# A change to a kernel

A Trainium2 kernel in raw Bass. Each change is traced through the code before it is run; then its result is given, and at the end why.

## The inputs

From the reference program:

~~~python
kernel_name = 'mk_adaln_d2_jaxref_r8_de5c29'
~~~

The reference program's inputs, by name, type and shape:

~~~text
L0_attn_x: float32 [2, 1024, 128]
L0_attn_Wq: float32 [128, 128]
L0_attn_Wk: float32 [128, 128]
L0_attn_Wv: float32 [128, 128]
L0_attn_Wo: float32 [128, 128]
L0_ffn_gamma1: float32 [128]
L0_ffn_Wq: float32 [128, 128]
L0_ffn_bq: float32 [128]
L0_ffn_Wdown: float32 [128, 64]
L0_ffn_bdown: float32 [64]
L0_ffn_Wup: float32 [64, 256]
L0_ffn_bup: float32 [256]
L0_ffn_Wo: float32 [128, 128]
L0_ffn_bo: float32 [128]
L0_ffn_gamma2: float32 [128]
L0_ffn_Wg: float32 [128, 8]
L0_ffn_bg: float32 [8]
L0_ffn_We: float32 [8, 128, 128]
L0_c: float32 [2, 128]
L0_wmod: float32 [128, 768]
L1_attn_Wq: float32 [128, 128]
L1_attn_bq: float32 [128]
L1_attn_Wk: float32 [128, 128]
L1_attn_bk: float32 [128]
L1_attn_Wv: float32 [128, 128]
L1_attn_bv: float32 [128]
L1_attn_Wo: float32 [128, 128]
L1_attn_bo: float32 [128]
L1_attn_Wqs: float32 [3, 8]
L1_attn_bqs: float32 [3]
L1_attn_Wks: float32 [3, 8]
L1_attn_bks: float32 [3]
L1_attn_Wvs: float32 [3, 8]
L1_attn_bvs: float32 [3]
L1_attn_temp: float32 []
L1_ffn_Wg: float32 [4, 128, 4]
L1_ffn_bg: float32 [4, 4]
L1_ffn_W1: float32 [4, 128, 512]
L1_ffn_b1: float32 [4, 512]
L1_ffn_W2: float32 [4, 512, 128]
L1_ffn_b2: float32 [4, 128]
L1_c: float32 [2, 128]
L1_wmod: float32 [128, 768]
~~~

## The kernel

This version passes the check below. Parts that the changes do not touch are left out, as marked.

~~~python
from contextlib import ExitStack
import numpy as np
import concourse.bass as bass
from concourse import mybir
P = 128
B, S, D = 2, 1024, 128
H, HD = 16, 8
TB = S // P
T = B * TB
PAIRS = H // 2
U = B * PAIRS
RING = 4
L = 64
E0 = 8
E1, F1, R1 = 4, 512, 4
FC = F1 // P
G = 4
GT = T // G
BIG = 1e30
ALU = mybir.AluOpType
ACT = mybir.ActivationFunctionType
AX = mybir.AxisListType
# ... lines 23 to 25 left out
C_ID, C_HM, C_REP, C_TIE, C_MSK, C_BLK, C_IS, C_MQ, C_MS, C_R3, C_HC = \
    0, 128, 144, 272, 288, 296, 424, 680, 936, 1192, 1320
C_END = 1336
VPAD = 24
POOL_INIT = 1
NM_LAG = 5
AHEAD = (20, 24)
POOL_SCORES = [1, 5, 6, 8, 9, 11, 12, 14, 15]
POOL_VALUES = [0, 2, 4, 5, 7, 9, 10, 12, 13, 15]
# ... lines 35 to 48 left out
def build(nc, io, out):
    ctx = ExitStack()
    with ctx:
        def sb(name, shape, dt=F32):
            return ctx.enter_context(nc.sbuf_tensor(name, shape, dt))
        def sem(name):
            return ctx.enter_context(nc.semaphore(name))
        PS = ctx.enter_context(nc.psum_tensor("PS", [P, 8, 512], F32))
        X = sb("X", [P, T, D])
        HX = sb("HX", [P, T, D])
        XH = sb("XH", [P, T, D])
        hT = sb("hT", [P, T * P])
        CST = sb("CST", [P, C_END])
        IDB = sb("IDB", [P, P], BF16)
        ISB = sb("ISB", [P, 3, 2, P], BF16)
        ONES = sb("ONES", [1, P])
        STAT = sb("STAT", [P, T, 6])
        ST1, ST2, ST3, ST4 = (sb(f"ST{n}", [P, T]) for n in range(1, 5))
        IDF = CST[:, C_ID:C_ID + P]
        WN = hT[:, 0:8 * P].rearrange("p (n c) -> p n c", n=8)
        WT = sb("WT", [P, 8, P])
        EPS = sb("EPS", [P, 2])
        W3 = sb("W3", [P, 2, P])
        WR = sb("WR", [P, 2, P])
        WS5 = sb("WS5", [HD, 10])
        BD = sb("BD", [P, 2, P])
        BCOL = sb("BCOL", [P, 3])
        BS5 = sb("BS5", [1, 10])
        BSX = sb("BSX", [1, 2, P])
        BAB = sb("BAB", [P, 2])
        WS9 = sb("WS9", [3, HD + 1])
        WQB = sb("WQB", [P, H, HD])
        SVB = sb("SVB", [P, H])
        BO1 = sb("BO1", [1, P])
        TEMP = sb("TEMP", [P, 1])
        CT = sb("CT", [P, 2, B])
        SC = sb("SC", [P, 2, B])
        SC2 = sb("SC2", [P, 2, B])
        HXF = HX[:, :, :].rearrange("p t d -> p (t d)")
        SCB = HXF[:, 0:4 * P].rearrange("p (l b n) -> p l b n", l=2, b=B)
        MODC = sb("MODC", [P, 2, 4, B])
        MODR = sb("MODR", [P, 2, B, 4, D])
        SGN = HXF[:, 4 * P:8 * P].rearrange("p (l b n) -> p l b n", l=2, b=B)
        FW = sb("FW", [P, 3, P])
        WUP = sb("WUP", [L + 1, 2 * D])
        LT = sb("LT", [L + 1, T * P])
        FB = sb("FB", [1, 2, P])
        FCOL = sb("FCOL", [P, 3])
        WG0 = sb("WG0", [P, E0])
        BG0 = sb("BG0", [P, E0])
        WE = sb("WE", [P, E0, D])
        WG1 = sb("WG1", [P, R1 + 1, E1])
        WGC = sb("WGC", [P, E1])
# ... lines 102 to 106 left out
        GW = sb("GW", [P, T, E0])
# ... lines 108 to 110 left out
        QT = keep.enter_context(nc.sbuf_tensor("QT", [P, RING, S], BF16))
        KT = keep.enter_context(nc.sbuf_tensor("KT", [P, RING, S], BF16))
        VA = keep.enter_context(nc.sbuf_tensor("VA", [P, VPAD + T * 2 * P + 8], F32))
        ZERO = keep.enter_context(nc.sbuf_tensor("ZERO", [2 * HD, S], BF16))
        VV = VA[:, VPAD:VPAD + T * 2 * P].rearrange("p (t u c) -> p t u c", t=T, u=PAIRS)
        over = ExitStack()
        def att(name, shape, dt=F32):
            return over.enter_context(nc.sbuf_tensor(name, shape, dt))
        QP = att("QP", [P, 3, T * P], BF16)
        KP = att("KP", [P, 3, T * P], BF16)
        PB = att("PB", [P, 4, 2, 512])
        OT = att("OT", [P, 2, 512])
        CSV = att("CSV", [P, 3 * 1024])
        COS, SIN = CSV[:, 0:S], CSV[:, S:2 * S]
        SVP = CSV[0:H, :].bitcast(BF16).rearrange("p (k n) -> p k n", k=3)
        NMA = att("NMA", [P, 2, 2, TB])
        NMB = att("NMB", [P, 2, 2, TB])
        NM = att("NM", [P, 2, 2, TB])
        NMR = att("NMR", [P, 2, TB])
        NMP = att("NMP", [P, 2, 2, 3, TB], BF16)
        NMT = att("NMT", [48, 2, P], BF16)
        DC = att("DC", [P, B, P])
        DR = att("DR", [P, B, P])
        PBF = PB[:, :, :, :].rearrange("p a b c -> p (a b c)")
        WMOD = PBF[:, 0:12 * D].rearrange("p (l n) -> p l n", l=2)
        TA = PBF[:, 0:3 * 512].rearrange("p (r n) -> p r n", r=3)
        TC = PBF[:, 3 * 512:5 * 512].rearrange("p (r n) -> p r n", r=2)
        TR = PBF[:, 5 * 512:8 * 512].rearrange("p (r n) -> p r n", r=3)
        AS = HXF[:, 0:1024].rearrange("p (r n) -> p r n", r=2)
        PT = HXF[:, 1024:2048].rearrange("p (r n) -> p r n", r=2)
        DCM = HXF.rearrange("p (b c n) -> p b c n", b=B, c=TB)
        over.close()
        over = ExitStack()
        QF = over.enter_context(nc.sbuf_tensor("QF", [P, T, 3 * P], F32))
        PRA = over.enter_context(nc.sbuf_tensor("PRA", [P, 4096], F32))
        SCQ = over.enter_context(nc.sbuf_tensor("SCQ", [P, T * H * H], F32))
        SCM = over.enter_context(nc.sbuf_tensor("SCM", [P, T * H], F32))
        SCL = over.enter_context(nc.sbuf_tensor("SCL", [P, T * H], F32))
        PRD = PRA[:, :].rearrange("p (a h g d) -> p a h g d", a=2, h=H, g=H)
        PRP = hT[:, :].rearrange("p (h g d) -> p h g d", h=H, g=H)
        SCR = SCQ[:, :].rearrange("p (t h g) -> p t h g", t=T, h=H)
# ... lines 152 to 155 left out
        CTH, CTL = (sb(n, [P, T * P], F32R) for n in ("CTH", "CTL"))
        HMH, HML = (sb(n, [P, 2 * FC, 512], F32R) for n in ("HMH", "HML"))
        XF = XH[:, :, :].rearrange("p t d -> p (t d)")
        HMF = XF.rearrange("p (r n) -> p r n", r=FC)
        HF = HX[:, :, :].rearrange("p t d -> p (t d)")
        CWB = HF[:, 0:1024].rearrange("p (r n) -> p r n", r=2)
        YS = HF[:, 1024:2048].rearrange("p (r n) -> p r n", r=2)
        GWS = sb("GWS", [P, GT, 2 * E1], F32R)
        CWT = sb("CWT", [2 * E1, 512], F32R)
        SLW = sb("SLW", [2 * E1, E1, P], F32R)
        CMP, CEQ = (sb(n, [P, GT, E1, E1]) for n in ("CMP", "CEQ"))
        SELE, SELL = (sb(n, [P, GT, E1]) for n in ("SELE", "SELL"))
# ... lines 168 to 182 left out
        def to3(ap, n):
            return ap.unsqueeze(2).broadcast_to([ap.shape[0], ap.shape[1], n])
        sched = [schedule(True), schedule(False)]
        def group(g):
            return slice(512 * g, 512 * g + 512)
# ... lines 188 to 213 left out
        def part(l, i, k):
            g, x = tiles[l][i]
            return {"q": QP, "k": KP, "s": SVP}[x][:, k, group(g)]
        def temp(l, i, ring):
            g, x = tiles[l][i]
            return ring[0:H, i % 3, :] if x == "s" else ring[:, i % 3, :]
        def maxima_known(ng, q):
            v, rest = divmod(q + 1 - NM_LAG, ng)
            return v - 1 if rest == 0 and 0 < v <= U else None
# ... lines 223 to 233 left out
        small_dmas, later_dmas = [], []
        def small(dst, src):
            small_dmas.append((dst, src))
        def later(dst, src):
            later_dmas.append((dst, src))
        small(CST[:, :], io["consts"])
# ... lines 240 to 248 left out
        def row(ap):
            return ap.rearrange("(a n) -> a n", a=1)
        def col(ap):
            return ap.rearrange("(n a) -> n a", a=1)
# ... lines 253 to 277 left out
        NSMALL, NLATER = 16 * len(small_dmas), 16 * len(later_dmas)
        @block.sync
        def _(sp):
            sp.dma_start(X[:, :, :], io["L0_attn_x"].rearrange("b (t p) d -> p (b t) d", p=P)).then_inc(s["x_loaded"], 16)
            for dst, src in small_dmas:
                sp.dma_start(dst, src, allow_slow_non_contiguous=True).then_inc(s["small_loaded"], 16)
            sp.dma_start(CSV[:, 0:2 * S], io["rope"].rearrange("p a n -> p (a n)")).then_inc(s["rope_loaded"], 16)
            for dst, src in later_dmas:
                sp.dma_start(dst, src, allow_slow_non_contiguous=True).then_inc(s["later_loaded"], 16)
            sp.dma_start(WE[:, :, :], io["L0_ffn_We"].rearrange("e d f -> d e f")).then_inc(s["experts_loaded"], 16)
            sp.dma_start(W1[:, :, :], io["L1_ffn_W1"].rearrange("e h f -> h e f")).then_inc(s["experts_loaded"], 16)
            for e in range(E1):
                sp.dma_start(W2[:, e, :, :], io["L1_ffn_W2"][e].rearrange("(c p) h -> p c h", p=P)).then_inc(s["experts_loaded"], 16)
            for l in range(2):
                granules, chunks = sched[l]
                ng = len(granules)
                def operands(u):
# ... lines 295 to 299 left out
                    for c in range(6):
                        sp.dma_start(KT[c:P:8, r, :], KP[rows, (0, 1, 2, 0, 1, 0)[c], tok]).then_inc(ready, 16)
                        sp.dma_start(QT[c:P:8, r, :], QP[rows, (0, 0, 0, 1, 1, 2)[c], tok]).then_inc(ready, 16)
                    sp.dma_start(QT[7:P:8, r, :], ZERO[:, :]).then_inc(ready, 16)
                    if l == 1:
                        for a in range(2):
                            sp.dma_start(KT[64 * a + 6:64 * a + 23:8, r, :], SVP[2 * pair + a:2 * pair + a + 1, :, tok])\
                                .then_inc(ready, 16)
                def maxima(u):
                    sp.wait_ge(s[f"nm_copied{l}"], u + 1)
                    for a in range(2):
                        sp.dma_start(QT[64 * a + 39:64 * a + 56:8, u % RING, :].rearrange("k (i n) -> k i n", n=P),
                                     NMT[24 * a:24 * a + 24, u % 2, :]).then_inc(s[f"m_in_{u % 2}{l}"], 16)
                def results(u):
                    b, pair, moved = u // PAIRS, u % PAIRS, s[f"o_out_{u % 2}{l}"]
                    sp.wait_ge(s[f"o_copied{l}"], u + 1)
                    for e in range(2):
                        sp.dma_start(hT[16 * pair:16 * pair + 16, S * b + 512 * e:S * b + 512 * e + 512],
                                     OT[64 * e + 24:64 * e + 40, u % 2, :]).then_inc(moved, 16)
                    sp.dma_start(DC[16 * pair:16 * pair + 16, b, :],
                                 OT[8:P:32, u % 2, :].rearrange("x (i n) -> x i n", n=P)).then_inc(moved, 16)
# ... lines 321 to 339 left out
        def _(pe):
# ... lines 341 to 346 left out
            mm(PS[:, 2, 0:10], CST[0:HD, C_REP:C_REP + P], WS5[:, :], start=True, stop=True)
            mm(PS[:, 2, 16:16 + HD + 1], CST[0:3, C_R3:C_R3 + P], WS9[:, :], start=True, stop=True).then_inc(s["rep_ready"], 1)
            pe.wait_ge(s["bd_ready"], 1)
            for n in range(2):
# ... lines 351 to 366 left out
            def each(g):
                return g + 1
            def transpose_tokens(src, full, copied, after):
                sm, value = after
                for g in range(G):
                    pe.wait_ge(sm, value(g))
                    if g >= 2:
                        pe.wait_ge(copied, g - 1)
                    for t in range(GT):
                        last = tr(PS[:, g % 2, P * t:P * t + P], src(GT * g + t), IDF)
                    last.then_inc(full, 1)
            def project(l):
                weight = {"q": WT[:, 4 * l, :], "k": WT[:, 4 * l + 1, :], "v": WT[:, 4 * l + 2, :],
                          "qr": WR[:, 0, :], "kr": WR[:, 1, :], "a": W3[:, 0, :], "b": W3[:, 1, :]}
                for k, (g, x) in enumerate(order[l]):
# ... lines 382 to 391 left out
                    else:
                        last = mm(PS[:, bank, :], weight[x], hT[:, group(g)], start=True, stop=not (l and x == "k"))
                        if l and x == "k":
                            name, value = freed[l][g, "b"]
                            pe.wait_ge(s[name], value)
                            last = mm(PS[:, bank, :], WQB[:, :, :].rearrange("p h d -> p (h d)"), PT[:, g % 2, :], start=False, stop=True)
                    last.then_inc(s[f"proj_psum{l}"], 1)
                for g, x in order[l][-6:]:
                    name, value = freed[l][g, x]
                    pe.wait_ge(s[name], value)
            def attention(l):
                granules, chunks = sched[l]
                nch, ng = len(chunks), len(granules)
                tasks, at = small_tasks[l]
                def bank_of(task):
                    k = at[task]
                    if k >= 3:
                        before = tasks[k - 3]
                        if before[0] == "mx":
                            pe.wait_ge(s[f"mx_reduced{l}"], before[1] * nch + before[2] + 1)
                        else:
                            pe.wait_ge(s[f"nm_copied{l}"], before[1] + 1)
                    return (4, 5, 7)[k % 3]
                def max_pair(v, n):
                    r = v % RING
                    if n == 0:
                        pe.wait_ge(s[f"qk_in_{r}{l}"], 16 * (13, 15)[l] * (v // RING + 1))
                    i, c, _, w = chunks[n]
                    banks = [bank_of(("mx", v, n + a)) for a in range(2)]
                    diag = l == 0 and 512 * c + w == P * (i + 1)
                    last = [mm(PS[:, banks[a], 0:w], QT[64 * a:64 * a + 64, r, P * i:P * i + P],
                               KT[64 * a:64 * a + 64, r, 512 * c:512 * c + w], start=True, stop=not diag) for a in range(2)]
                    if diag:
                        for h in range(2):
                            last = [mm(PS[:, banks[a], w - P:w], ISB[64 * a:64 * a + 64, 0, h, :], ISB[64 * a:64 * a + 64, 1, h, :],
                                       start=False, stop=h == 1) for a in range(2)]
                    for ins in last:
                        ins.then_inc(s[f"mx_full{l}"], 1)
                def turn_maxima(v):
                    bank = bank_of(("nm", v))
                    pe.wait_ge(s[f"nm_split{l}"], v + 1)
                    tr(PS[0:48, bank, 0:P // 2].bitcast(BF16), NMP[:, v % 2, :, :, :].rearrange("p a k i -> p (a k i)"), IDB[:, :])\
                        .then_inc(s[f"nm_psum{l}"], 1)
                def scores(u, g):
                    half, j, q0 = granules[g]
                    r, n = u % RING, u * ng + g
                    if n >= 2:
                        pe.wait_ge(s[f"exp_done{l}"], n - 1)
                    diag = l == 0 and j >= 4 * half
                    last = [mm(PS[:, 2 * (n % 2) + a, q0:512], KT[64 * a:64 * a + 64, r, P * j:P * j + P],
                               QT[64 * a:64 * a + 64, r, 512 * half + q0:512 * half + 512], start=True, stop=not diag) for a in range(2)]
                    if diag:
                        for h in range(2):
                            last = [mm(PS[:, 2 * (n % 2) + a, q0:q0 + P], ISB[64 * a:64 * a + 64, 0, h, :],
                                       ISB[64 * a:64 * a + 64, 2, h, :], start=False, stop=h == 1) for a in range(2)]
                    last[1].then_inc(s[f"st_full{l}"], 1)
                def values(u, j):
                    b, pair = u // PAIRS, u % PAIRS
                    mine = [(g, half, q0) for g, (half, jj, q0) in enumerate(granules) if jj == j]
                    pe.wait_ge(s[f"exp_done{l}"], u * ng + mine[-1][0] + 1)
                    if j == 0 and u:
                        pe.wait_ge(s[f"o_copied{l}"], u)
                    at_v = VPAD + 2 * P * (TB * b + j) + 32 * pair
# ... lines 455 to 461 left out
                def maxima(q):
                    if q < U * ng:
                        max_pair(q // ng, 2 * (q % ng))
                def turns(q):
                    if maxima_known(ng, q) is not None:
                        turn_maxima(maxima_known(ng, q))
# ... lines 468 to 555 left out
            def product(o, wh, wl, xh, xl, start, stop):
                mm(o, wh, xl, start=start, stop=False)
                mm(o, wl, xh, start=False, stop=False)
                return mm(o, wh, xh, start=False, stop=stop)
            def up(x, g, e):
                tok = slice(512 * g, 512 * g + 512)
                for f in range(FC):
                    pe.wait_ge(s["g_gelu"], x * 16 + FC * e + f + 1)
                    product(PS[:, 2 + f, :], W1H[:, e, P * f:P * f + P], W1L[:, e, P * f:P * f + P],
                            CTH[:, tok], CTL[:, tok], True, True).then_inc(s["g_up"], 1)
            def down(x, e):
                pe.wait_ge(s["g_y_read"], x * E1 + e + 1)
                for f in range(FC):
                    pe.wait_ge(s["g_lo"], x * 16 + FC * e + f + 5)
                    n = (FC * e + f) % (2 * FC)
                    last = product(PS[:, 6 + e % 2, :], W2H[:, e, f, :], W2L[:, e, f, :], HMH[:, n, :], HML[:, n, :],
                                   f == 0, f == FC - 1)
                last.then_inc(s["g_y"], 1)
            def weights(x, e):
                if e == 0:
                    pe.wait_ge(s["g_cwr"], x + 1)
                elif e >= 2:
                    pe.wait_ge(s["g_cwb"], x * E1 + 2 * e - 2)
                mm(PS[:, int(e == 1), :], SLW[:, e, :], CWT[:, :], start=True, stop=True).then_inc(s["g_cwT"], 1)
            def turn_weights(x):
                pe.wait_ge(s["g_cw"], x + 1)
                pe.wait_ge(s["g_cwb"], x * E1 + 1)
                for t in range(GT):
                    last = tr(PS[0:2 * E1, 0, P * t:P * t + P], GWS[:, t, :].bitcast(F32), IDF)
                last.then_inc(s["g_cwp"], 1)
            def logits(x, g):
                pe.wait_ge(s["g_cur"], x + 1)
                for t in range(GT):
                    last = mm(PS[:, 1, E1 * t:E1 * t + E1], hT[:, 512 * g + P * t:512 * g + P * t + P], WGC[:, :], start=True, stop=True)
                last.then_inc(s["g_lg"], 1)
# ... lines 591 to 621 left out
        def _(act):
            A = nc.scalar.activation
# ... lines 624 to 632 left out
            def project(l):
                def high(i):
                    act.wait_ge(s[f"tile_ready{l}"], i + 1)
                    A(part(l, i, 0), temp(l, i, TA), ACT.Copy).then_inc(s[f"high_ready{l}"], 1)
                def middle(i):
                    act.wait_ge(s[f"rest_ready{l}"], i + 1)
                    A(part(l, i, 1), temp(l, i, TR), ACT.Copy).then_inc(s[f"mid_ready{l}"], 1)
                i = 0
                for k, (g, x) in enumerate(order[l]):
                    bank = 2 + k % 6
                    if x == "v":
                        act.wait_ge(s[f"proj_psum{l}"], k + 1)
                        A(VV[:, GT * g:GT * g + GT, :, 0:2 * HD],
                          PS[:, bank, :].rearrange("p (t u c) -> p t u c", t=GT, u=PAIRS), ACT.Copy).then_inc(s[f"v_copied{l}"], 1)
                    elif x == "a":
                        act.wait_ge(s[f"proj_psum{l}"], k + 1)
                        if g >= 2:
                            name, value = freed[l][g - 2, "b"]
                            act.wait_ge(s[name], value)
                        A(AS[:, g % 2, :], PS[:, bank, :], ACT.Identity, bias=BAB[:, 0:1]).then_inc(s[f"a_copied{l}"], 1)
                    elif x in ("q", "k", "s"):
                        high(i)
# ... lines 655 to 658 left out
            def attention(l):
# ... lines 660 to 662 left out
                def exp(u, g):
                    half, j, q0 = granules[g]
                    n = u * ng + g
                    act.wait_ge(s[f"st_full{l}"], n + 1)
                    if u or j >= 2:
                        act.wait_ge(s[f"pv_done{l}"], u * TB + j - 1)
                    A(PB[:, 2 * (j % 2) + half, :, q0:512], PS[:, 2 * (n % 2):2 * (n % 2) + 2, q0:512], ACT.Exp, scale=scale)\
                        .then_inc(s[f"exp_done{l}"], 1)
                def copy_maxima(v):
                    k = small_tasks[l][1]["nm", v]
                    act.wait_ge(s[f"nm_psum{l}"], v + 1)
                    if v >= 2:
                        act.wait_ge(s[f"m_in_{v % 2}{l}"], 32 * (v // 2))
                    A(NMT[:, v % 2, :], PS[0:48, (4, 5, 7)[k % 3], 0:P // 2].bitcast(BF16), ACT.Copy).then_inc(s[f"nm_copied{l}"], 1)
                def copy_result(u):
                    act.wait_ge(s[f"pv_done{l}"], (u + 1) * TB)
                    if u >= 2:
                        act.wait_ge(s[f"o_out_{u % 2}{l}"], 48 * (u // 2))
                    A(OT[:, u % 2, :], PS[:, 6, :], ACT.Copy).then_inc(s[f"o_copied{l}"], 1)
# ... lines 682 to 692 left out
                copy_result(U - 1)
            def copy_hT(full, copied, scale=None, bias=None):
                for g in range(G):
                    act.wait_ge(full, g + 1)
                    if scale is None:
                        A(hT[:, 512 * g:512 * g + 512], PS[:, g % 2, :], ACT.Copy).then_inc(copied, 1)
                    elif bias is None:
                        A(hT[:, 512 * g:512 * g + 512], PS[:, g % 2, :], ACT.Copy, scale=scale(g)).then_inc(copied, 1)
                    else:
                        A(hT[:, 512 * g:512 * g + 512], PS[:, g % 2, :], ACT.Identity, scale=scale(g), bias=bias(g))\
                            .then_inc(copied, 1)
# ... lines 704 to 745 left out
            def gelu(x, e):
                for f in range(FC):
                    n = FC * e + f
                    act.wait_ge(s["g_up"], x * 16 + n + 1)
                    act.wait_ge(s["g_lo"], x * 16 + n + 1)
                    A(HMF[:, f, :], PS[:, 2 + f, :], ACT.Gelu_apprx_tanh, bias=B1[:, e, f:f + 1])
                    if f == 0:
                        act.wait_ge(s["g_y"], x * E1 + e + 1)
                    A(HMH[:, n % (2 * FC), :], PS[:, 2 + f, :], ACT.Gelu_apprx_tanh, bias=B1[:, e, f:f + 1])\
                        .then_inc(s["g_gelu"], 1)
            def tanh(x, g):
                act.wait_ge(s["g_tanh_in"], x + 1)
                A(GW[:, GT * g:GT * g + GT, E1:2 * E1], GW[:, GT * g:GT * g + GT, E1:2 * E1], ACT.Tanh).then_inc(s["g_tanh"], 1)
# ... lines 759 to 769 left out
        def _(dve):
            V = nc.vector
            step_n = [0]
            def link(ins):
                step_n[0] += 1
                ins.then_inc(s["dve_step"], 1)
                dve.wait_ge(s["dve_step"], step_n[0])
            def settle():
                link(V.memset(ST1[:, :], 0.0))
            def batch_row(l, b, k):
                return MODR[:, l, b, k, :].unsqueeze(1).broadcast_to([P, TB, D])
            def scale_groups(src, ready):
                for g in range(G):
                    t = slice(GT * g, GT * g + GT)
                    V.tensor_tensor(XH[:, t, :], src[:, t, :], to3(ST1[:, t], D), ALU.mult).then_inc(ready, 1)
                dve.wait_ge(ready, G)
            def layernorm(var, std, ready):
                for t in range(T):
                    last = V.bn_stats(STAT[:, t, :], X[:, t, :])
                link(last)
                V.tensor_tensor(ST1[:, :], STAT[:, :, 1], STAT[:, :, 4], ALU.subtract)
                V.tensor_tensor(ST2[:, :], STAT[:, :, 2], STAT[:, :, 5], ALU.add)
                link(V.tensor_tensor(ST4[:, :], STAT[:, :, 1], STAT[:, :, 4], ALU.add))
                V.tensor_scalar(ST4[:, :], ST4[:, :], 0.5, None, ALU.mult)
                link(V.tensor_tensor(ST1[:, :], ST1[:, :], ST1[:, :], ALU.mult))
                link(V.scalar_tensor_tensor(ST2[:, :], ST1[:, :], D / 4.0, ST2[:, :], ALU.mult, ALU.add))
                dve.sem_inc(var, 1)
                link(V.tensor_tensor(XH[:, :, :], X[:, :, :], to3(ST4[:, :], D), ALU.subtract))
                dve.wait_ge(*std)
                link(V.reciprocal(ST1[:, :], ST3[:, :]))
                if ready is None:
                    link(V.tensor_tensor(XH[:, :, :], XH[:, :, :], to3(ST1[:, :], D), ALU.mult))
                else:
                    scale_groups(XH, ready)
            def squares(t):
                link(V.tensor_tensor(XH[:, t, :], HX[:, t, :], HX[:, t, :], ALU.mult))
                link(V.tensor_reduce(ST2[:, t], XH[:, t, :], AX.X, ALU.add))
            def rmsnorm(var, std, ready):
                dve.sem_inc(var, 1)
                dve.wait_ge(*std)
                link(V.reciprocal(ST1[:, :], ST3[:, :]))
                scale_groups(HX, ready)
            def modulate(l):
                for b in range(B):
                    t = slice(TB * b, TB * b + TB)
                    V.tensor_tensor(HX[:, t, :], XH[:, t, :], batch_row(l, b, 2), ALU.mult)
                settle()
                for b in range(B):
                    t = slice(TB * b, TB * b + TB)
                    last = V.tensor_tensor(HX[:, t, :], HX[:, t, :], batch_row(l, b, 1), ALU.add)
                link(last)
            def project(l):
                def tile(i):
# ... lines 823 to 827 left out
                    if l == 0:
                        tok = slice(512 * (g % 2), 512 * (g % 2) + 512)
                        V.tensor_tensor(dst, src, COS[:, tok], ALU.mult).then_inc(s["proj_read0"], 1)
                        dve.wait_ge(s["proj_psum0"], k + 2)
                        V.tensor_tensor(TC[:, i % 2, :], PS[:, 2 + (k + 1) % 6, :], SIN[:, tok], ALU.mult).then_inc(s["proj_read0"], 1)
                        dve.wait_ge(s["proj_read0"], freed[0][g, x + "r"][1])
                        V.tensor_tensor(dst, dst, TC[:, i % 2, :], ALU.add).then_inc(s["tile_ready0"], 1)
                    else:
                        if x == "q":
# ... lines 837 to 839 left out
                        else:
                            ins = V.tensor_scalar(dst, PS[0:H, 2 + k % 6, :], TEMP[0:H, 0:1], None, ALU.mult)
                        ins.then_inc(s["proj_read1"], 1)
                        dve.wait_ge(s["proj_read1"], freed[1][g, x][1])
                        dve.sem_inc(s["tile_ready1"], 1)
                def rest(i):
                    dve.wait_ge(s[f"high_ready{l}"], i + 1)
                    if i >= 3:
                        dve.wait_ge(s[f"parts_ready{l}"], i - 2)
                    V.tensor_tensor(temp(l, i, TR), temp(l, i, TA), part(l, i, 0), ALU.subtract).then_inc(s[f"rest_ready{l}"], 1)
                i = 0
                for k, (g, x) in enumerate(order[l]):
# ... lines 852 to 863 left out
                rest(i - 1)
            def attention(l):
                granules, chunks = sched[l]
                nch = len(chunks)
                tasks, at = small_tasks[l]
                def reduce(v, n):
                    i, c, a, w = chunks[n]
                    bank = (4, 5, 7)[at["mx", v, n] % 3]
                    if n == 0 and v >= 2:
                        dve.wait_ge(s[f"nm_split{l}"], v - 1)
                    dst = NM if l == 0 and i < 4 else (NMA, NMB)[c]
                    dve.wait_ge(s[f"mx_full{l}"], v * nch + n + 1)
                    V.tensor_reduce(dst[:, v % 2, a, i:i + 1], PS[:, bank, 0:w], AX.X, ALU.max, negate=True)\
                        .then_inc(s[f"mx_reduced{l}"], 1)
                for v in range(U):
                    for n in range(nch):
                        reduce(v, n)
                    dve.wait_ge(s[f"mx_reduced{l}"], (v + 1) * nch)
                    lo = 4 if l == 0 else 0
                    V.tensor_tensor(NM[:, v % 2, :, lo:TB], NMA[:, v % 2, :, lo:TB], NMB[:, v % 2, :, lo:TB], ALU.min)\
                        .then_inc(s[f"nm_ready{l}"], 1)
                for b in range(B):
                    for n in range(2):
                        dve.wait_ge(s[f"o_out_{n}{l}"], 48 * (PAIRS // 2) * (b + 1))
                    link(V.reciprocal(DR[:, b, :], DC[:, b, :]))
                    V.tensor_tensor(DCM[:, b, :, :], DR[:, b, :].unsqueeze(1).broadcast_to([P, TB, P]),
                                    to3(CST[:, C_MSK:C_MSK + TB], P), ALU.mult).then_inc(s[f"dc_ready{l}"], 1)
                for g in range(G):
                    dve.wait_ge(s[f"rb_psum{l}"], g + 1)
                    V.tensor_tensor(hT[:, group(g)], hT[:, group(g)], PS[:, g, :], ALU.mult).then_inc(s[f"norm_done{l}"], 1)
            def residual(l, full, added, k):
                for g in range(G):
                    dve.wait_ge(full, g + 1)
                    t = slice(GT * g, GT * g + GT)
                    b = GT * g // TB
                    link(V.tensor_tensor(XH[:, t, :], PS[:, 4 + g % 2, :].rearrange("p (t d) -> p t d", t=GT),
                                         MODR[:, l, b, k, :].unsqueeze(1).broadcast_to([P, GT, D]), ALU.mult))
                    dve.sem_inc(added, 1)
                    link(V.tensor_tensor(X[:, t, :], X[:, t, :], XH[:, t, :], ALU.add))
# ... lines 903 to 932 left out
            V.tensor_tensor(SVB[:, :], CST[:, C_HC:C_HC + H], PS[:, 2, 16 + HD:17 + HD].broadcast_to([P, H]), ALU.mult)
            V.tensor_tensor(WQB[:, :, :], to3(CST[:, C_HC:C_HC + H], HD),
                            PS[:, 2, 16:16 + HD].unsqueeze(1).broadcast_to([P, H, HD]), ALU.mult).then_inc(s["bd_ready"], 1)
            dve.wait_ge(s["w3_ready"], 1)
# ... lines 937 to 945 left out
            for l in range(2):
                if l == 0:
                    dve.wait_ge(s["mod_rows_copied"], 1)
                    MR = MODR[:, :, :, :, :].rearrange("p l b k d -> p (l b) k d")
                    SG = SGN[:, :, :, :].rearrange("p l b d -> p (l b) d")
                    for k in (0, 3):
                        link(V.tensor_scalar(SG, MR[:, :, k, :], 0.0, 2.0, ALU.is_ge, ALU.mult))
                        link(V.tensor_scalar(SG, SG, -1.0, None, ALU.add))
                        link(V.tensor_tensor(MR[:, :, k, :], MR[:, :, k, :], SG, ALU.mult))
                        link(V.tensor_scalar(MR[:, :, k, :], MR[:, :, k, :], 0.25, None, ALU.max))
                        link(V.tensor_tensor(MR[:, :, k, :], MR[:, :, k, :], SG, ALU.mult))
                    link(V.tensor_scalar(MR[:, :, 2, :], MR[:, :, 2, :], 1.0, None, ALU.add))
                else:
                    layernorm(s["stats_var1"], (s["stats_std1"], 1), s["xhat_ready1"])
                if l == 0:
                    dve.wait_ge(s["rope_loaded"], 16)
                else:
                    link(V.tensor_tensor(BO1[:, :], BO1[:, :], BSX[0:1, 0, :], ALU.add))
                project(l)
                attention(l)
                residual(l, s[f"o_psum{l}"], s[f"o_added{l}"], 0)
                if l == 0:
                    dve.wait_ge(s["later_loaded"], NLATER)
                    layernorm(s["f_stats"], (s["f_std"], 1), None)
                    modulate(0)
                    squares(slice(0, T))
                    rmsnorm(s["f_stats"], (s["f_std"], 2), s["f_h"])
                    def pair_products(dst, t):
                        q = QF[:, t, 0:P].rearrange("p (h d) -> p h d", h=H).unsqueeze(2).broadcast_to([P, H, H, HD])
                        kk = QF[:, t, P:3 * P].rearrange("p (g e) -> p g e", g=H)[:, :, 0:HD].unsqueeze(1).broadcast_to([P, H, H, HD])
                        return V.tensor_tensor(dst, q, kk, ALU.mult)
                    def value_products(dst, t):
                        pr = SCR[:, t, :, :].unsqueeze(2).broadcast_to([P, H, HD, H])
                        vv = QF[:, t, P:3 * P].rearrange("p (g e) -> p e g", g=H)[:, HD:2 * HD, :].unsqueeze(1).broadcast_to([P, H, HD, H])
                        return V.tensor_tensor(dst.rearrange("p h g d -> p (h g d)").rearrange("p (h d g) -> p h d g", h=H, d=HD), pr, vv, ALU.mult)
                    scr = SCR[:, :, :, :].rearrange("p t h g -> p (t h) g")
                    def head_scores(c):
                        for t in range(TB * c, TB * c + TB):
                            if t in POOL_SCORES:
                                n = POOL_SCORES.index(t)
                                dve.wait_ge(s["f_prod"], n + 1)
                                last = V.tensor_reduce(SCR[:, t, :, :], (PRD[:, 1], PRP)[n % 2], AX.X, ALU.add)
                                last.then_inc(s["f_prod_used"], 1)
                            else:
# ... lines 990 to 997 left out
                    def head_values(c):
# ... lines 999 to 1001 left out
                        for t in range(TB * c, TB * c + TB):
                            if t in POOL_VALUES:
                                n = POOL_VALUES.index(t) + len(POOL_SCORES)
                                dve.wait_ge(s["f_prod"], n + 1)
                                pb = (PRD[:, 1], PRP)[n % 2].rearrange("p h g d -> p (h g d)").rearrange("p (x g) -> p x g", g=H)
                                V.tensor_reduce(XH[:, t, :], pb, AX.X, ALU.add).then_inc(s["f_prod_used"], 1)
                            else:
                                link(value_products(PRD[:, 0, :, :, :], t))
# ... lines 1010 to 1059 left out
            V.tensor_tensor(W2L[:, :, :, :].rearrange("p e f n -> p (e f n)"), W2[:, :, :, :].rearrange("p e f n -> p (e f n)"),
                            W2H[:, :, :, :].rearrange("p e f n -> p (e f n)").bitcast(F32), ALU.subtract).then_inc(s["g_split"], 1)
            dve.sem_inc(s["g_cwb"], 1)
            dve.sem_inc(s["g_lo"], 4)
# ... lines 1064 to 1066 left out
            cnt = [0]
            def glink(ins, base):
                cnt[0] += 1
                ins.then_inc(s["g_step"], 1)
                dve.wait_ge(s["g_step"], base + cnt[0])
            def gate(r, base):
                V.tensor_copy(WGC[:, :], WG1[:, r, :]).then_inc(s["g_wg"], 1)
                glink(V.tensor_copy(ST1[:, 0:E1], BG1[:, r, :]), base)
# ... lines 1075 to 1094 left out
            def chosen_weights(x, g, base):
                t = slice(GT * g, GT * g + GT)
                lw, th = GW[:, t, 0:E1], GW[:, t, E1:2 * E1]
                dve.wait_ge(s["g_tanh"], x + 1)
                glink(V.tensor_scalar(th, th, 0.5, 0.5, ALU.mult, ALU.add), base)
                glink(V.tensor_tensor(lw, th, SELE[:, :, :], ALU.mult), base)
                glink(V.tensor_copy(GWS[:, :, 0:E1], lw), base)
                V.tensor_tensor(GWS[:, :, E1:2 * E1], lw, GWS[:, :, 0:E1].bitcast(F32), ALU.subtract).then_inc(s["g_cw"], 1)
            def rows_of_weights(x):
                dve.wait_ge(s["g_cwp"], x + 1)
                V.tensor_copy(CWT[:, :], PS[0:2 * E1, 0, :]).then_inc(s["g_cwr"], 1)
            def lows(x, e):
                for f in range(FC):
                    n = FC * e + f
                    dve.wait_ge(s["g_gelu"], x * 16 + n + 5)
                    V.tensor_tensor(HML[:, n % (2 * FC), :], HMF[:, f, :], HMH[:, n % (2 * FC), :].bitcast(F32), ALU.subtract)\
                        .then_inc(s["g_lo"], 1)
            def spread(x, e):
                dve.wait_ge(s["g_cwT"], x * E1 + e + 1)
                dve.wait_ge(s["g_y_read"], x * E1 + e + 1)
                V.tensor_copy(CWB[:, e % 2, :], PS[:, int(e == 1), :]).then_inc(s["g_cwb"], 1)
            def weigh(x, e):
                dve.wait_ge(s["g_y"], x * E1 + e + 3)
                dve.wait_ge(s["g_cwb"], x * E1 + e + 2)
                dve.wait_ge(s["g_acc"], x * E1 + e + 1)
                V.scalar_tensor_tensor(YS[:, e % 2, :], PS[:, 6 + e % 2, :], B2C[:, e:e + 1], CWB[:, e % 2, :], ALU.add, ALU.mult)\
                    .then_inc(s["g_y_read"], 1)
# ... lines 1122 to 1157 left out
        def _(pool):
            Q = nc.gpsimd
            pn = [0]
            def plink(ins):
                pn[0] += 1
                ins.then_inc(s["pool_init"], 1)
                pool.wait_ge(s["pool_init"], pn[0])
            for at, q, k in ((0, 1.0, 0.0), (32, 0.0, 1.0), (64, 1.0, 0.0), (96, 0.0, 1.0)):
                Q.memset(KT[at:at + 32, :, :].rearrange("p r n -> p (r n)"), k)
                Q.memset(QT[at:at + 32, :, :].rearrange("p r n -> p (r n)"), q)
            plink(Q.memset(ZERO[:, :], 0.0))
            assert pn[0] == POOL_INIT
            pool.wait_ge(s["weights_copied"], 1)
            for n in range(2):
                w = WT[:, n, :].rearrange("p (h d) -> p h d", h=H)
                r = WR[:, n, :].rearrange("p (h d) -> p h d", h=H)
                Q.tensor_scalar(r[:, :, 0:4], w[:, :, 4:8], -1.0, None, ALU.mult)
                last = Q.tensor_copy(r[:, :, 4:8], w[:, :, 0:4])
            last.then_inc(s["wr_ready"], 1)
            for l in range(2):
                steps = [0]
                def nlink(ins):
                    steps[0] += 1
                    ins.then_inc(s[f"nm_step{l}"], 1)
                    pool.wait_ge(s[f"nm_step{l}"], steps[0])
                for i in range(len(tiles[l])):
                    pool.wait_ge(s[f"mid_ready{l}"], i + 1)
                    Q.tensor_tensor(part(l, i, 2), temp(l, i, TR), part(l, i, 1), ALU.subtract).then_inc(s[f"parts_ready{l}"], 1)
                for v in range(U):
                    pool.wait_ge(s[f"nm_ready{l}"], v + 1)
                    if v >= 2:
                        pool.wait_ge(s[f"nm_psum{l}"], v - 1)
                    m, p = NM[:, v % 2, :, :], NMP[:, v % 2, :, :, :]
                    nlink(Q.tensor_copy(p[:, :, 0, :], m))
                    nlink(Q.tensor_tensor(NMR[:, :, :], m, p[:, :, 0, :], ALU.subtract))
                    nlink(Q.tensor_copy(p[:, :, 1, :], NMR[:, :, :]))
                    nlink(Q.tensor_tensor(NMR[:, :, :], NMR[:, :, :], p[:, :, 1, :], ALU.subtract))
                    Q.tensor_copy(p[:, :, 2, :], NMR[:, :, :]).then_inc(s[f"nm_split{l}"], 1)
                if l == 0:
                    pool.wait_ge(s["f_qkv_copied"], POOL_SCORES[0] + 1)
                    for n, t in enumerate(POOL_SCORES + POOL_VALUES):
                        dst = (PRD[:, 1], PRP)[n % 2]
                        if n == 1:
                            pool.wait_ge(s["f_qkv_copied"], T)
                        if n >= 2:
                            pool.wait_ge(s["f_prod_used"], n - 1)
                        if n < len(POOL_SCORES):
                            q = QF[:, t, 0:P].rearrange("p (h d) -> p h d", h=H).unsqueeze(2).broadcast_to([P, H, H, HD])
                            kk = QF[:, t, P:3 * P].rearrange("p (g e) -> p g e", g=H)[:, :, 0:HD].unsqueeze(1).broadcast_to([P, H, H, HD])
                            Q.tensor_tensor(dst, q, kk, ALU.mult).then_inc(s["f_prod"], 1)
                        else:
                            pool.wait_ge(s["f_exp"], 2 if t >= TB else 1)
                            pr = SCR[:, t, :, :].unsqueeze(2).broadcast_to([P, H, HD, H])
                            vv = QF[:, t, P:3 * P].rearrange("p (g e) -> p e g", g=H)[:, HD:2 * HD, :].unsqueeze(1).broadcast_to([P, H, HD, H])
                            Q.tensor_tensor(dst.rearrange("p h g d -> p (h g d)").rearrange("p (h d g) -> p h d g", h=H, d=HD),
                                            pr, vv, ALU.mult).then_inc(s["f_prod"], 1)
            def parts(g):
                tok = slice(512 * g, 512 * g + 512)
                Q.tensor_copy(CTH[:, tok], hT[:, tok]).then_inc(s["g_pstep"], 1)
                return tok
            for g in range(G):
                pool.wait_ge(s["g_hT_copied"], g + 1)
                tok = parts(g)
                pool.wait_ge(s["g_pstep"], g + 1)
                Q.tensor_tensor(CTL[:, tok], hT[:, tok], CTH[:, tok].bitcast(F32), ALU.subtract).then_inc(s["g_cur"], 1)
            with pool.Fori(0, R1) as r:
                for g in range(G):
# ... lines 1225 to 1233 left out
                    pool.wait_ge(s["g_pstep"], x + G + 1)
                    Q.tensor_tensor(CTL[:, tok], hT[:, tok], CTH[:, tok].bitcast(F32), ALU.subtract).then_inc(s["g_cur"], 1)
_INS = ['L0_attn_x', 'L0_attn_Wq', 'L0_attn_Wk', 'L0_attn_Wv', 'L0_attn_Wo', 'L0_ffn_gamma1', 'L0_ffn_Wq', 'L0_ffn_bq',
        'L0_ffn_Wdown', 'L0_ffn_bdown', 'L0_ffn_Wup', 'L0_ffn_bup', 'L0_ffn_Wo', 'L0_ffn_bo', 'L0_ffn_gamma2', 'L0_ffn_Wg',
# ... lines 1238 to 1241 left out
def constants():
# ... lines 1243 to 1246 left out
    c[p % HD, C_REP + p] = 1.0
    for e in range(E1):
        c[:, C_TIE + E1 * e:C_TIE + E1 * e + e] = 1.0
    pair, e, a, i = p // 16, p // 8 % 2, p // 4 % 2, p % 4
    c[p, C_MSK + 4 * e + i] = 1.0
    c[:, C_BLK:C_BLK + P] = (2 * pair + a)[:, None] == (p // HD)[None, :]
    masks = (np.eye(P), -BIG * np.triu(np.ones((P, P)), 1), -BIG * np.tril(np.ones((P, P)), -1))
    for h in range(2):
        for r in range(2):
            rows = slice(64 * r, 64 * r + 64)
            for at, m in zip((C_IS, C_MQ, C_MS), masks):
                c[rows, at + P * h:at + P * h + P] = m[64 * h:64 * h + 64, :]
    for n in range(48):
        c[n % 3, C_R3 + n] = 1.0
        c[n % 3, C_R3 + 64 + n] = -1.0
        c[n, C_HC + n // 3] = 1.0
        c[64 + n, C_HC + n // 3] = 1.0
    return c
def rotations():
    inv = (1.0 / np.float32(10000.0) ** (np.arange(0, HD, 2, dtype=np.float32) / np.float32(HD))).astype(np.float32)
    ang = np.outer(np.arange(S, dtype=np.float32), inv).astype(np.float32)
    at = np.arange(P) % 4
    return np.ascontiguousarray(np.stack([np.cos(ang).astype(np.float32).T[at], np.sin(ang).astype(np.float32).T[at]], 1))
def kernel(**inputs):
    import numpy as _np
    import concourse.bacc as _bacc
    from concourse import mybir as _mybir
    from concourse.bass_utils import run_bass_kernel_spmd as _run
    nc = _bacc.Bacc("TRN2", target_bir_lowering=False, num_devices=1)
    arrays, io = {}, {}
    for name in _INS:
# ... lines 1278 to 1281 left out
        io[name] = nc.dram_tensor(f"in_{name}", a.shape, _mybir.dt.from_np(a.dtype), kind="ExternalInput").ap()
    arrays["in_consts"] = constants()
    io["consts"] = nc.dram_tensor("in_consts", (P, C_END), F32, kind="ExternalInput").ap()
    arrays["in_rope"] = rotations()
    io["rope"] = nc.dram_tensor("in_rope", (P, 2, S), F32, kind="ExternalInput").ap()
    out = nc.dram_tensor("out_x", (B, S, D), F32, kind="ExternalOutput").ap()
# ... lines 1288 to 1291 left out
~~~

## The check

Each version is built for the chip and then run in the instruction-level simulator with its race detector on. The run must end, and the outputs must be finite and agree with the reference within bounds. A version can fail by a data race, a semaphore race, a deadlock, NaN or inf, wrong values, a read of memory that it has not written, or a refusal by the build. The simulator fills memory that was never written with NaN and refuses most reads of bytes that still belong to an earlier tile. The race detector takes semaphore waits and drains, with what follows from them, as order. Queue order serves between TensorE's matmuls and transposes, except in the row-tile case below; on another engine it does not order a compute instruction's write after an earlier compute instruction's read, whatever the distance. It also counts as data races, when nothing orders them, two engines on one PSUM bank and 32-partition quadrant, reads included; two matmuls from different row tiles of one tiling mode into one bank and quadrant; and two Pool instructions in which different Q7 cores both read or both write the same 16 partitions, the cores being counted from each operand's start partition. A wait on an engine's compute instruction covers its earlier compute instructions. Most reads of SBUF or PSUM bytes last written under another tensor's name are refused, padding included.

## Change 1, to the kernel above

~~~diff
--- before.py
+++ after.py
@@ -121,6 +121,7 @@
         PB = att("PB", [P, 4, 2, 512])
         OT = att("OT", [P, 2, 512])
         CSV = att("CSV", [P, 3 * 1024])
+        CAUSAL = att("CAUSAL", [P, 512])
         COS, SIN = CSV[:, 0:S], CSV[:, S:2 * S]
         SVP = CSV[0:H, :].bitcast(BF16).rearrange("p (k n) -> p k n", k=3)
         NMA = att("NMA", [P, 2, 2, TB])
@@ -418,15 +419,9 @@
                         pe.wait_ge(s[f"qk_in_{r}{l}"], 16 * (13, 15)[l] * (v // RING + 1))
                     i, c, _, w = chunks[n]
                     banks = [bank_of(("mx", v, n + a)) for a in range(2)]
-                    diag = l == 0 and 512 * c + w == P * (i + 1)
-                    last = [mm(PS[:, banks[a], 0:w], QT[64 * a:64 * a + 64, r, P * i:P * i + P],
-                               KT[64 * a:64 * a + 64, r, 512 * c:512 * c + w], start=True, stop=not diag) for a in range(2)]
-                    if diag:
-                        for h in range(2):
-                            last = [mm(PS[:, banks[a], w - P:w], ISB[64 * a:64 * a + 64, 0, h, :], ISB[64 * a:64 * a + 64, 1, h, :],
-                                       start=False, stop=h == 1) for a in range(2)]
-                    for ins in last:
-                        ins.then_inc(s[f"mx_full{l}"], 1)
+                    for a in range(2):
+                        mm(PS[:, banks[a], 0:w], QT[64 * a:64 * a + 64, r, P * i:P * i + P],
+                           KT[64 * a:64 * a + 64, r, 512 * c:512 * c + w], start=True, stop=True).then_inc(s[f"mx_full{l}"], 1)
                 def turn_maxima(v):
                     bank = bank_of(("nm", v))
                     pe.wait_ge(s[f"nm_split{l}"], v + 1)
@@ -873,14 +868,20 @@
                         dve.wait_ge(s[f"nm_split{l}"], v - 1)
                     dst = NM if l == 0 and i < 4 else (NMA, NMB)[c]
                     dve.wait_ge(s[f"mx_full{l}"], v * nch + n + 1)
-                    V.tensor_reduce(dst[:, v % 2, a, i:i + 1], PS[:, bank, 0:w], AX.X, ALU.max, negate=True)\
-                        .then_inc(s[f"mx_reduced{l}"], 1)
+                    if l == 0 and 512 * c + w == P * (i + 1):
+                        spill = 512 * (a + 2 * (i % 2))
+                        if v * nch + n > 2:
+                            dve.wait_ge(s[f"mx_reduced{l}"], v * nch + n - 2)
+                        V.tensor_tensor_reduce(HXF[:, spill:spill + w], PS[:, bank, 0:w], CAUSAL[:, 512 - w:512], 1.0, -3e38, ALU.add, ALU.max,
+                                               dst[:, v % 2, a, i:i + 1]).then_inc(s[f"mx_reduced{l}"], 1)
+                    else:
+                        V.tensor_reduce(dst[:, v % 2, a, i:i + 1], PS[:, bank, 0:w], AX.X, ALU.max).then_inc(s[f"mx_reduced{l}"], 1)
                 for v in range(U):
                     for n in range(nch):
                         reduce(v, n)
                     dve.wait_ge(s[f"mx_reduced{l}"], (v + 1) * nch)
                     lo = 4 if l == 0 else 0
-                    V.tensor_tensor(NM[:, v % 2, :, lo:TB], NMA[:, v % 2, :, lo:TB], NMB[:, v % 2, :, lo:TB], ALU.min)\
+                    V.tensor_tensor(NM[:, v % 2, :, lo:TB], NMA[:, v % 2, :, lo:TB], NMB[:, v % 2, :, lo:TB], ALU.max)\
                         .then_inc(s[f"nm_ready{l}"], 1)
                 for b in range(B):
                     for n in range(2):
@@ -958,6 +959,8 @@
                 else:
                     layernorm(s["stats_var1"], (s["stats_std1"], 1), s["xhat_ready1"])
                 if l == 0:
+                    V.memset(CAUSAL[:, 0:384], 0.0)
+                    V.tensor_copy(CAUSAL[:, 384:512], CST[:, C_MQ:C_MQ + P])
                     dve.wait_ge(s["rope_loaded"], 16)
                 else:
                     link(V.tensor_tensor(BO1[:, :], BO1[:, :], BSX[0:1, 0, :], ALU.add))
@@ -1188,11 +1191,11 @@
                     if v >= 2:
                         pool.wait_ge(s[f"nm_psum{l}"], v - 1)
                     m, p = NM[:, v % 2, :, :], NMP[:, v % 2, :, :, :]
-                    nlink(Q.tensor_copy(p[:, :, 0, :], m))
-                    nlink(Q.tensor_tensor(NMR[:, :, :], m, p[:, :, 0, :], ALU.subtract))
-                    nlink(Q.tensor_copy(p[:, :, 1, :], NMR[:, :, :]))
-                    nlink(Q.tensor_tensor(NMR[:, :, :], NMR[:, :, :], p[:, :, 1, :], ALU.subtract))
-                    Q.tensor_copy(p[:, :, 2, :], NMR[:, :, :]).then_inc(s[f"nm_split{l}"], 1)
+                    nlink(Q.tensor_scalar(p[:, :, 0, :], m, -1.0, None, ALU.mult))
+                    nlink(Q.tensor_tensor(NMR[:, :, :], m, p[:, :, 0, :], ALU.add))
+                    nlink(Q.tensor_scalar(p[:, :, 1, :], NMR[:, :, :], -1.0, None, ALU.mult))
+                    nlink(Q.tensor_tensor(NMR[:, :, :], NMR[:, :, :], p[:, :, 1, :], ALU.add))
+                    Q.tensor_scalar(p[:, :, 2, :], NMR[:, :, :], -1.0, None, ALU.mult).then_inc(s[f"nm_split{l}"], 1)
                 if l == 0:
                     pool.wait_ge(s["f_qkv_copied"], POOL_SCORES[0] + 1)
                     for n, t in enumerate(POOL_SCORES + POOL_VALUES):
@@ -1256,6 +1259,7 @@
             rows = slice(64 * r, 64 * r + 64)
             for at, m in zip((C_IS, C_MQ, C_MS), masks):
                 c[rows, at + P * h:at + P * h + P] = m[64 * h:64 * h + 64, :]
+    c[:, C_MQ:C_MQ + P] = masks[1]
     for n in range(48):
         c[n % 3, C_R3 + n] = 1.0
         c[n % 3, C_R3 + 64 + n] = -1.0
~~~

### Trace

1. The hunks, in order.
 - Allocation: new `CAUSAL`, [P, 512] F32, 2048 B per partition, between `CSV` and `NMA` in the `over` scope.
 - `max_pair` (PE): the `ISB` mask matmuls go. Each `a` gets one start/stop matmul into its bank of (4, 5, 7), with one `mx_full` increment.
 - `reduce` (DVE): diagonal chunks of layer 0 use `tensor_tensor_reduce`, reading PSUM and `CAUSAL`, spilling into `HXF[:, spill:spill + w]`, accumulator into `dst`. A self-wait on `mx_reduced` is added. `negate=True` goes, and `ALU.min` becomes `ALU.max`.
 - DVE layer 0 setup: a memset and a copy fill `CAUSAL`.
 - Pool split: negations move to the three `p` writes; the subtractions become additions.
 - `constants`: `C_MQ` columns 0..127 become the whole mask.

2. Does `CAUSAL` upset the overlaid memory? Before it, the `over` scope holds QP 12288 + KP 12288 + PB 16384 + OT 4096 + CSV 12288 = 57344 B. The second scope has QF 24576 + PRA 16384 + SCQ 16384 = 57344 B, then SCM 1024 and SCL 1024. Those two now lie on `CAUSAL` rather than on `NMA` and its neighbours. `CAUSAL` is touched only for l == 0, before the FFN, so layer 1 never reads it after SCM has written there. The FFN's SCM writes come after attention 0, whose `CAUSAL` reads are covered by the DVE's `mx_reduced` waits and everything chained behind them. Layer 1 rewrites NMA, NMB, NM and NMP before reading them. Lines 102 to 110 and 152 to 155 are partly left out, so no exact space total forms; growth is 2 KiB, and the printed buffers of this phase come to roughly 169 KiB of about 208 KiB usable.

3. Is `CAUSAL` ready for its first reader? `V.memset(CAUSAL[:, 0:384], 0.0)` and `V.tensor_copy(CAUSAL[:, 384:512], ...)` touch disjoint columns and are not linked. The Trainium skill's VectorE page warns that a same-engine read after write needs a semaphore. Between them and attention comes `project(0)`, where later DVE instructions increment `proj_read0` and the DVE executes `dve.wait_ge(s["proj_read0"], freed[0][g, x + "r"][1])`. Such a wait covers the earlier instructions. The copy's source is CST, already read by DVE for `SVB`, and CST is loaded in one DMA, so its bytes are present. All 512 columns are written.

4. Do mask and chunk agree? `schedule` is left out; its use requires pairs (n, n+1) with a = 0, 1, and 2·ng = nch. For layer 0 the causal shapes are c = 0, w = 128(i+1) for i < 4, and for i ≥ 4 a 512-wide c = 0 chunk plus a c = 1 chunk of 128(i+1) − 512. At i = 0, w = 128, `CAUSAL[:, 384:512]` is the mask alone. At i = 3, w = 512, 384 zeros then the mask. At i = 5, c = 1, w = 256: 512 + 256 = 768 = 128·6, so it is diagonal, with 128 zeros then the mask. For i = 5, c = 0, 512 is not 768: plain reduction. The mask is `-BIG * np.triu(..., 1)`: row is query, column is key, matching the output layout (partition = query, free = key). Unmasked columns add 0.0, and −1e30 keeps everything finite above the seed −3e38.

5. Does rewriting `C_MQ` damage another consumer? The second index of ISB, 1, fed only the removed matmuls; `scores` uses indices 0 and 2, which come from `C_IS` and `C_MS`. `masks` is assigned before the loop and still in scope. No conflict.

6. Is the new instruction legal? Its inputs are one PSUM tensor and one SBUF tensor; the PSUM page allows at most one PSUM tensor input on VectorE. Output and accumulator are fp32 in SBUF, and all operands start at partition 0. The arguments read as out, in0, in1, scale 1.0, seed −3e38, add, max, accumulator. The Trainium skill does not give the builder's signature, so nothing here contradicts that order; a small build risk remains.

7. Are spill writes ordered against each other? Slots are 512·(a + 2(i % 2)): 0, 512, 1024, 1536, each at most 512 wide, inside 2048 columns. Let N = v·nch + n. The wait `mx_reduced >= N − 2` covers instructions 0..N−3. With pairs in i order, n = 0, 1 are i = 0; 2, 3 are i = 1; 4, 5 reuse the slots of 0, 1. N = 4 waits for 2, covering 0 and 1. N = 5 waits for 3, covering 1. For i ≥ 4 the distance is larger. At the wrap, n = 2 of v = 1 gives N = 26, waits for 24, and covers i = 7 of v = 0 (22, 23); the end-of-v wait `(v + 1) * nch` covers them too. N ≤ 2 needs none, because those slots are fresh. Each wait asks for earlier increments of the same in-order engine, so it cannot hang.

8. Does the spill hit live data in HX? SCB and SGN occupy columns 0..1023. The SG operations are linked, and the DVE has waited for `mod_rows_copied`, behind the matmuls that consume the broadcast rows. AS is written only for x == "a", and PT is read for l == 1. DCM, also HXF, is written after the last `dve.wait_ge(s[f"mx_reduced{l}"], (v + 1) * nch)`, so that DVE write after write is ordered. `modulate(0)` overwrites HX later still. What looked like the most dangerous alias is bounded on both sides.

9. Does removing the mask matmuls lose a synchronisation? `bank_of` still waits for `mx_reduced` or `nm_copied` before reuse. The `a` = 0 and 1 matmuls, on row tiles 0 and 64, go to different banks. `mx_full` gains one per matmul in order, the same total of 24 per v, and TensorE completes matmuls in program order by the skill. The reduction still increments `mx_reduced` once per chunk, so PE's values hold.

10. Signs. `NM` now holds +m. Pool writes p0 = bf16(−m), NMR = m + p0, p1 = bf16(−NMR), NMR = NMR + p1, p2 = −NMR, summing to −m as before. Example m = 3.01: p0 is near −3.01, the residual is small, and p1 is its negation. Rounding is symmetric in sign. Layer 1 drops `negate` and takes max of NMA and NMB; layer 0 rows i < 4 go directly to NM and `lo = 4` skips them. Consumers of `NM` visible are the Pool lines alone. The `nlink` chain and the `nm_split` count stay.

11. No fault survives. The riskiest access is the spill into `HXF`; the new `mx_reduced` wait closes its reuse and the per-v `mx_reduced` wait closes DCM. What remains is the unseen signature of `tensor_tensor_reduce` and the left-out `schedule`. The forecast is a pass.

Verdict before the run: it passes the check (chance of passing: 82 in 100).

### Result

The version passed the check. It also gave the right result on a Trainium2 chip.

## Why change 1 passed

A near version failed with a data race:

~~~text
RaceCondition: Single-core race (core 0)
WRITE(HX) without proper synchronization with prior op WRITE(HX) which is DVE instruction #106, but this WRITE is only synchronized with DVE instructions through #104.
Prior Instruction I-9763 : DVE TENSOR_TENSOR_REDUCE_ADD_MAX wait:S[mx_full0]>=1 out=[dt.float32@HX_set:[[2048, 128], [1, 128]], dt.float32@NM_set:[[32, 128], [1, 1]]] in=[dt.float32@PS_set+2048:[[4096, 128], [1, 128]], dt.float32@CAUSAL_set+384:[[512, 128], [1, 128]], -300000000000000000000000000000000000000, 1] isa_opcode=174 verify=True op_name=TENSOR_TENSOR_REDUCE_ADD_MAX rd1_en=True subdim=0 shape=CustomDveShape.TTSS imm2=0.0 row=1 perf_max=0 stateful=False 
[cut]
~~~

From that version to this one:

~~~diff
--- before.py
+++ after.py
@@ -870,5 +870,8 @@
                     dve.wait_ge(s[f"mx_full{l}"], v * nch + n + 1)
                     if l == 0 and 512 * c + w == P * (i + 1):
-                        V.tensor_tensor_reduce(HXF[:, 0:w], PS[:, bank, 0:w], CAUSAL[:, 512 - w:512], 1.0, -3e38, ALU.add, ALU.max,
+                        spill = 512 * (a + 2 * (i % 2))
+                        if v * nch + n > 2:
+                            dve.wait_ge(s[f"mx_reduced{l}"], v * nch + n - 2)
+                        V.tensor_tensor_reduce(HXF[:, spill:spill + w], PS[:, bank, 0:w], CAUSAL[:, 512 - w:512], 1.0, -3e38, ALU.add, ALU.max,
                                                dst[:, v % 2, a, i:i + 1]).then_inc(s[f"mx_reduced{l}"], 1)
                     else:
~~~

The place most easily broken is the throwaway output of the masked reduction. `tensor_tensor_reduce` must write its full elementwise result somewhere, and layer 0 sends it to `HXF`, once per diagonal chunk. Two such writes to the same columns need an order, and the check does not accept queue order on the DVE for them.

Two lines keep it right. `spill = 512 * (a + 2 * (i % 2))` gives four areas of 512 columns, so the same one returns only two diagonal rows later. `dve.wait_ge(s[f"mx_reduced{l}"], v * nch + n - 2)` then covers reductions 0 to v·nch + n − 3. For chunk 4 that is 0 and 1, and chunk 0 is the one that used its area.

The near version wrote `HXF[:, 0:w]` every time, with no such `mx_reduced` wait in `reduce`; its only wait there for the first chunks was the one on `mx_full`. Its message reports a WRITE(HX) not ordered after the prior WRITE(HX), DVE instruction #106, the writer being synchronized only through #104. The prior instruction waits for `mx_full0` >= 1 and reads 128 columns with `CAUSAL` at offset 384, so it is the first diagonal chunk; the later writer is cut off, likely the next diagonal chunk. The rule comes from the message and the stated check.

The trace in hindsight. The forecast was right. Step 7 decided it: the four slots and the wait for N − 2 are exactly what the near version lacks. Its recount holds: N = 4 waits for 2 and covers 0 and 1, and N = 26 waits for 24.

Step 7 assumed the pair order of a left-out `schedule`, step 4 its chunk shapes, and step 2 could not form a space total. Step 8 leaned on partly unseen code for the earlier users of `HXF`. Step 6 left the signature of `tensor_tensor_reduce` open. The pass settles that signature, the space and the earlier `HXF` users for the check; the run on the chip gave the right result as well.

To carry over. When a fused reduction on the DVE also writes a throwaway elementwise output, treat that output as a real write: check that each reuse of its columns follows a semaphore wait that covers the previous writer, or an explicit drain.
